# Moving the last batches' residual-bias add and causal masking of the exponentials from GpSimd to VectorE in the attention phase

A Trainium2 kernel in raw Bass, reviewed for correctness before it was run.

## The reference

~~~python
import numpy as np
import jax
import jax.numpy as jnp
def _softmax(x, axis=-1):
    return jax.nn.softmax(x, axis=axis)
def _gelu(x):
    return jax.nn.gelu(x, approximate=True)
def _silu(x):
    return jax.nn.silu(x)
def _sigmoid(x):
    return jax.nn.sigmoid(x)
def _layernorm(x, axis=-1, eps=1e-05):
    m = jnp.mean(x, axis=axis, keepdims=True)
    v = jnp.var(x, axis=axis, keepdims=True)
    return (x - m) / jnp.sqrt(v + eps)
def _scatter_add(tgt, idx, src, axis=0):
    return tgt.at[idx].add(src)
def _segment_sum(src, seg, n):
    return jax.ops.segment_sum(src, seg, n)
kernel_name = 'mk_seq_postln_d1_jaxref_r8_2d77d4'
def setup_inputs(seed: int=0):
    np.random.seed(seed)
    _w = jnp.asarray
    def _L0_attn_setup():
        import jax, jax.numpy as jnp
        import numpy as np
        import math
        DIM = 128
        NUM_HEADS = 16
        HEAD_DIM = DIM // NUM_HEADS
        B, S = (2, 256)
        key = jax.random.key(seed)
        ks = jax.random.split(key, 9)
        sc = 0.02
        return {'x': jax.random.normal(ks[0], (B, S, DIM), jnp.float32), 'Wq': jax.random.normal(ks[1], (DIM, DIM), jnp.float32) * sc, 'bq': jax.random.normal(ks[2], (DIM,), jnp.float32) * sc, 'Wk': jax.random.normal(ks[3], (DIM, DIM), jnp.float32) * sc, 'bk': jax.random.normal(ks[4], (DIM,), jnp.float32) * sc, 'Wv': jax.random.normal(ks[5], (DIM, DIM), jnp.float32) * sc, 'bv': jax.random.normal(ks[6], (DIM,), jnp.float32) * sc, 'Wo': jax.random.normal(ks[7], (DIM, DIM), jnp.float32) * sc, 'bo': jax.random.normal(ks[8], (DIM,), jnp.float32) * sc}
    _L0_attn_in = _L0_attn_setup()
    def _L0_ffn_setup():
        import jax, jax.numpy as jnp
        import numpy as np
        HIDDEN = 128
        FFN = 512
        NUM_EXPERTS = 8
        TOP_K = 2
        BATCH, SEQ = (2, 256)
        key = jax.random.key(seed)
        ks = jax.random.split(key, 6)
        s_h = 1.0 / np.sqrt(HIDDEN)
        s_f = 1.0 / np.sqrt(FFN)
        return {'hidden_states': jax.random.normal(ks[0], (BATCH, SEQ, HIDDEN), jnp.float32), 'gate_w': jax.random.uniform(ks[1], (HIDDEN, NUM_EXPERTS), jnp.float32, -s_h, s_h), 'gate_b': jax.random.uniform(ks[2], (NUM_EXPERTS,), jnp.float32, -s_h, s_h), 'w1': jax.random.uniform(ks[3], (NUM_EXPERTS, HIDDEN, FFN), jnp.float32, -s_h, s_h), 'w3': jax.random.uniform(ks[4], (NUM_EXPERTS, HIDDEN, FFN), jnp.float32, -s_h, s_h), 'w2': jax.random.uniform(ks[5], (NUM_EXPERTS, FFN, HIDDEN), jnp.float32, -s_f, s_f)}
    _L0_ffn_in = _L0_ffn_setup()
    _d = {'L0_attn_x': _L0_attn_in['x'], 'L0_attn_Wq': _L0_attn_in['Wq'], 'L0_attn_bq': _L0_attn_in['bq'], 'L0_attn_Wk': _L0_attn_in['Wk'], 'L0_attn_bk': _L0_attn_in['bk'], 'L0_attn_Wv': _L0_attn_in['Wv'], 'L0_attn_bv': _L0_attn_in['bv'], 'L0_attn_Wo': _L0_attn_in['Wo'], 'L0_attn_bo': _L0_attn_in['bo'], 'L0_ffn_gate_w': _L0_ffn_in['gate_w'], 'L0_ffn_gate_b': _L0_ffn_in['gate_b'], 'L0_ffn_w1': _L0_ffn_in['w1'], 'L0_ffn_w3': _L0_ffn_in['w3'], 'L0_ffn_w2': _L0_ffn_in['w2']}
    _x0 = _d['L0_attn_x']
    _d['L0_attn_x'] = jax.random.normal(jax.random.fold_in(jax.random.key(seed), 1), (16, 512, 128), dtype=_x0.dtype)
    del _x0
    return _d
def reference(L0_attn_x, L0_attn_Wq, L0_attn_bq, L0_attn_Wk, L0_attn_bk, L0_attn_Wv, L0_attn_bv, L0_attn_Wo, L0_attn_bo, L0_ffn_gate_w, L0_ffn_gate_b, L0_ffn_w1, L0_ffn_w3, L0_ffn_w2):
    def _L0_attn_ref(x, Wq, bq, Wk, bk, Wv, bv, Wo, bo):
        import jax, jax.numpy as jnp
        import numpy as np
        import math
        DIM = 128
        NUM_HEADS = 16
        HEAD_DIM = DIM // NUM_HEADS
        B, S = (2, 256)
        b, s, d = x.shape
        h, hd = (NUM_HEADS, HEAD_DIM)
        def split_heads(t):
            return t.reshape(b, s, h, hd).transpose(0, 2, 1, 3)
        q = split_heads(x @ Wq + bq)
        k = split_heads(x @ Wk + bk)
        v = split_heads(x @ Wv + bv)
        scores = jnp.einsum('bhqd,bhkd->bhqk', q, k) / math.sqrt(hd)
        causal = jnp.tril(jnp.ones((s, s), dtype=bool))
        scores = jnp.where(causal[None, None], scores, jnp.asarray(-10000.0, scores.dtype))
        probs = jax.nn.softmax(scores, axis=-1)
        ctx = jnp.einsum('bhqk,bhkd->bhqd', probs, v)
        ctx = ctx.transpose(0, 2, 1, 3).reshape(b, s, d)
        return ctx @ Wo + bo
    def _L0_ffn_ref(hidden_states, gate_w, gate_b, w1, w3, w2):
        import jax, jax.numpy as jnp
        import numpy as np
        HIDDEN = 128
        FFN = 512
        NUM_EXPERTS = 8
        TOP_K = 2
        BATCH, SEQ = (2, 256)
        B, S, D = hidden_states.shape
        T = B * S
        x = hidden_states.reshape(T, D)
        logits = x @ gate_w + gate_b
        probs = jax.nn.softmax(logits.astype(jnp.float32), axis=-1)
        top_w, top_idx = jax.lax.top_k(probs, TOP_K)
        top_w = top_w / jnp.sum(top_w, axis=-1, keepdims=True)
        combine = jnp.zeros((T, NUM_EXPERTS), jnp.float32)
        combine = combine.at[jnp.arange(T)[:, None], top_idx].set(top_w)
        combine = combine.astype(x.dtype)
        h = jax.nn.silu(jnp.einsum('td,edf->tef', x, w1)) * jnp.einsum('td,edf->tef', x, w3)
        out_e = jnp.einsum('tef,efd->ted', h, w2)
        out = jnp.einsum('ted,te->td', out_e, combine)
        return out.reshape(B, S, D)
    x = L0_attn_x
    x = _layernorm(x + _L0_attn_ref(x, L0_attn_Wq, L0_attn_bq, L0_attn_Wk, L0_attn_bk, L0_attn_Wv, L0_attn_bv, L0_attn_Wo, L0_attn_bo), axis=-1)
    x = _layernorm(x + _L0_ffn_ref(x, L0_ffn_gate_w, L0_ffn_gate_b, L0_ffn_w1, L0_ffn_w3, L0_ffn_w2), axis=-1)
    return x
_drawn_inputs = setup_inputs
def setup_inputs(seed=0):
    import zlib
    import numpy as np
    out = dict(_drawn_inputs(seed))
    spreads = {}
    factors = {'L0_attn_Wq': 8.0,
     'L0_attn_bq': 8.0,
     'L0_attn_Wk': 8.0,
     'L0_attn_bk': 64.0,
     'L0_attn_Wv': 7.865,
     'L0_attn_bv': 8.0,
     'L0_attn_Wo': 6.326,
     'L0_ffn_gate_b': 3.279,
     'L0_attn_bo': 4.217}
    for name, (base, spread) in spreads.items():
        noise = np.random.default_rng([zlib.crc32(name.encode()), seed]).standard_normal(out[name].shape)
        drawn = base * np.exp(spread * noise) if base else spread * noise
        out[name] = jnp.asarray(drawn.astype(out[name].dtype))
    for name, factor in factors.items():
        out[name] = (out[name] * factor).astype(out[name].dtype)
    return out
~~~

## The kernel before

This version passed the check below.

Parts that the change does not touch are left out, as marked.

~~~python
from contextlib import ExitStack
import concourse.bass as bass
from concourse import mybir
F32 = mybir.dt.float32
F32R = mybir.dt.float32r
BF16 = mybir.dt.bfloat16
I32 = mybir.dt.int32
ALU = mybir.AluOpType
ACT = mybir.ActivationFunctionType
AX = mybir.AxisListType
P = 128
D = 128
H = 16
HD = D // H
S = 512
NT = S // P
EPS = 1e-5
SCALE = float(HD) ** -0.5
MASKED = -1.0e30
ONES_16 = 1.0 + 0x3F80 / 2**23
PARTS = 3
SPLIT_ROWS = PARTS * PARTS * HD
STACK = SPLIT_ROWS + PARTS
PAIR = 2
LAG = 12
HALF = H // 2
GROUP = 4
NG = H // GROUP
DIAG, LONG, SHORT = S, S, S // 2
HEAD_P = DIAG + LONG + SHORT
E = 8
TOP_K = 2
FF = 512
FC = FF // P
PERIOD = 6
FIRST_STEPS = 8
ROUTING_STEPS = {-1: (0,), 0: (1, 2), 1: (3, 4), 2: (5, 6), 3: (7, 8), 4: (9,), 5: (10,), 6: (11, 12), 7: (13, 14)}
TILES_STEP, RANKS_STEP = 4, 6
CG = 4
ZERO_COLS = 8 * D
ROUTING_SLOTS = {0: (0,), 1: (1, 2), 2: (3, 4), 3: (5, 6), 4: (7, 8), 6: (10,), 8: (12,), 9: (13,), 10: (14,)}
SCATTER_SLOT = 10
SCATTERS = ((2, 1), (2, 1), (2, 1), (1, 1), (1, 1))
UPPER_STEPS = {(0, 12 + n): (2 * n, 2 * n + 1) for n in range(4)} | {(1, n): (8 + n,) for n in range(8)}
LOWER_STEPS = {(0, 14 + n): (2 * n, 2 * n + 1) for n in range(2)} | {(1, n): (4 + n,) for n in range(12)}
SUM_COL = HD
MISC = [
# ... lines 48 to 51 left out
LATE = 5
class Turn:
    def __init__(self, j, c, B, steady=False):
        self.j, self.c, self.B, self.steady = j, c, B, steady
    def has(self, k):
        return k is not None if self.steady else self.among(self.c, k)
    def among(self, c, k):
        return c == self.B - 3 if k is None else 0 <= c + k < self.B
    def batch(self, k):
        return self.j * 2 + (self.c + (k or 0))
    def parity(self, k):
# ... lines 63 to 67 left out
    def misc_count(self, name):
        n = 0
        for i in range(-1, self.c + 1):
            for _, other, k in MISC:
                if self.among(i, k):
                    n += 1
                if i == self.c and other == name:
                    return self.j * (2 * sum(k is not None for _, _, k in MISC)) + n
def turns(eng, B, body):
    first = 3
    pairs = (B - 3 - first) // 2
# ... lines 79 to 87 left out
class Routing:
    def __init__(self, nc, ctx, a, logits, x1, B):
# ... lines 90 to 96 left out
        def sb(name, shape, dt=F32):
            return ctx.enter_context(nc.sbuf_tensor(name, shape, dt))
        def sem(name):
            return ctx.enter_context(nc.semaphore(name))
        self.x_slots, self.y_slots = (
            [nc.dram_tensor(f"{name}{c}", [n * P, D], F32, kind="Internal").ap() for c, n in enumerate(self.blocks)]
# ... lines 103 to 161 left out
    def constants(self, pool):
        pool.iota(self.iota_i[:], [[-1, E]], base=E, channel_multiplier=0).then_inc(self.iota_made, 1)
        pool.iota(self.block_i[:], [[1, max(self.blocks)]], base=0, channel_multiplier=0).then_inc(self.iota_made, 1)
        pool.memset(self.earlier[:], 1.0).then_inc(self.made, 1)
        pool.memset(self.ones16[:], 1.0).then_inc(self.made, 1)
        pool.memset(self.ones_row[:], 1.0).then_inc(self.made, 1)
        pool.wait_ge(self.made, 3)
        pool.affine_select(out=self.earlier[:], in_=self.earlier[:], compare_op=ALU.is_ge, fill=0.0, base=-1,
                           pattern=[[1, P]], channel_multiplier=-1).then_inc(self.made, 1)
    def scatter(self, pool, c, count=None):
        t0, n = self.chunks[c]
# ... lines 173 to 186 left out
    def count_tiles(self, pe, c, bank):
        n = self.chunks[c][1]
        pe.wait_ge(self.made, 4)
        pe.wait_ge(self.chosen_made, c + 1)
        return pe.matmul(bank[:, 0:n * E], self.ones16[:], self.chosen[:, 0:n, :].rearrange("p n e -> p (n e)"), start=True, stop=True)
# ... lines 192 to 195 left out
    def vector(self, dve, c, stage, bank=None, read=None, value=None):
# ... lines 197 to 238 left out
        elif stage == 7:
            link(v.tensor_tensor(one_hot2, ranks, per_tile(first_rank), ALU.is_equal))
            v.tensor_tensor(self.chosen[:, 0:n, :], one_hot1, one_hot2, ALU.add).then_inc(self.chosen_made, 1)
        elif stage == 8:
            link(v.tensor_tensor(total, prob1, prob2, ALU.add))
# ... lines 244 to 261 left out
        elif stage == 11:
            v.tensor_tensor(match, bank[:, 0:n * E].rearrange("p (n e) -> p n e", e=E), ends_t.rearrange("p e n -> p n e"),
                            ALU.add).then_inc(read, 1)
            dve.wait_ge(read, value)
        elif stage in (12, 13):
            k = stage - 12
            link(v.tensor_tensor(prob, match, (one_hot1, one_hot2)[k], ALU.mult))
            link(v.tensor_reduce(first_rank, prob, AX.X, ALU.add))
            v.tensor_copy(self.slot[k][:, t0:t0 + n], first_rank).then_inc(self.slots_made, 1)
            dve.wait_ge(self.slots_made, TOP_K * c + k + 1)
        elif stage == 14:
            e_of, by = self.block_e[:, 0:nb], self.block_no[:, 0:nb]
            link(v.tensor_scalar(e_of, by, ends[0:1, 0:1], None, ALU.is_ge))
            for e in range(1, E - 1):
                link(v.scalar_tensor_tensor(out=e_of, in0=by, scalar=ends[0:1, e:e + 1], in1=e_of, op0=ALU.is_ge, op1=ALU.add))
            v.tensor_scalar(self.w_offset[:, self.first_block[c]:self.first_block[c] + nb], e_of, float(FF), None,
                            ALU.mult).then_inc(self.offsets_made, 1)
def attention(nc, ctx, a, x1, logits, arena, both_probs, routing, B):
    def sb(name, shape, dt=F32):
        return ctx.enter_context(nc.sbuf_tensor(name, shape, dt))
    def sem(name):
        return ctx.enter_context(nc.semaphore(name))
    stack_cols = H * S
    def stack(parity, which):
        n = stack_cols // 2
        at = (2 * parity + which) * n
        return arena[:, at:at + n].bitcast(BF16).rearrange("p (h t) -> p h t", h=H)
    q_stack = [stack(p, 0) for p in range(2)]
    k_stack = [stack(p, 1) for p in range(2)]
    wq, wk, wv, wo = (sb(n, [P, D]) for n in ("wq", "wk", "wv", "wo"))
    qk_bias = sb("qk_bias", [P, 2])
    v_bias = sb("v_bias", [P, D])
    o_bias = sb("o_bias", [P, D])
    gate_w = sb("gate_w", [P, 8])
    gate_bias = sb("gate_bias", [P, NT, 8])
    ident = sb("ident", [P, P])
    ident16 = sb("ident16", [P, P], BF16)
    above = sb("above", [P, NT, P], BF16)
    x_t = [sb(f"x_t{p}", [P, S]) for p in range(2)]
    qk = sb("qk", [P, 2, S])
    rest = sb("rest", [P, 2, S])
    part = [sb(f"part{n}", [P, 2, S], BF16) for n in range(PARTS)]
    v_aug = [sb(f"v_aug{p}", [P, NT, H, 16]) for p in range(2)]
    row_max = sb("row_max", [P, 2, NT, HALF])
    off_max = sb("off_max", [P, 2, NT - 1, HALF])
    max_rest = sb("max_rest", [P, NT, HALF])
    max_part = sb("max_part", [P, 2, NT, PARTS, HALF], BF16)
    max_rows = [sb(f"max_rows{h}", [PARTS * HALF, S], BF16) for h in range(2)]
    probs = [both_probs[:, p * GROUP * HEAD_P:(p + 1) * GROUP * HEAD_P] for p in range(2)]
    def probs_of(g, first, count):
        strip = lambda at, width: probs[g % 2][:, GROUP * at + first * width:GROUP * at + (first + count) * width]
        return strip(0, DIAG), strip(DIAG, LONG), strip(DIAG + LONG, SHORT)
    ctx_t = [sb(f"ctx_t{p}", [P, NG, S]) for p in range(2)]
    inv_sum = sb("inv_sum", [P, H])
    res = sb("res", [P, NT, D])
    stats = sb("stats", [P, NT, 6])
    mean_var = sb("mean_var", [P, NT, 2])
# ... lines 319 to 327 left out
    def bank(name):
        return ctx.enter_context(nc.psum_tensor(name, [P, S], F32))
# ... lines 330 to 334 left out
    consts_loaded = sem("consts_loaded")
    made = sem("made")
    ones_made = sem("ones_made")
    x_t_loaded = [sem(f"x_t_loaded{p}") for p in range(2)]
# ... lines 339 to 348 left out
    m_taken = sem("m_taken")
    masked = sem("masked")
    parts_written = [sem(f"parts_written{p}") for p in range(2)]
    part1_made = sem("part1_made")
# ... lines 353 to 358 left out
    max_copied = sem("max_copied")
    x_plus_made = sem("x_plus_made")
    sums_inverted = sem("sums_inverted")
    x1_kept = sem("x1_kept")
    stats_made = sem("stats_made")
    mean_made = sem("mean_made")
    rstd_made = sem("rstd_made")
    var_eps_made = sem("var_eps_made")
    mean_negated = sem("mean_negated")
    shift_made = sem("shift_made")
    normed = sem("normed")
    FIRST_CONSTS = ((wq, a["wq"]), (qk_bias, a["qk_bias"]), (wk, a["wk"]))
    CONSTS = ((wv, a["wv"]), (wo, a["wo"]), (v_bias, a["v_bias"]),
              (o_bias, a["o_bias"]), (gate_w, a["gate_w"]), (gate_bias, a["gate_bias"]))
    scratch = nc.dram_tensor("parts", [2, 2, PARTS, HD, H, S], BF16, kind="Internal").ap()
    STACK_COPIES = [(q_stack, 0, PARTS * c, 0, PARTS) for c in range(PARTS)]
    for c in range(PARTS):
        STACK_COPIES.append((k_stack, 1, PARTS * c, c, PARTS - c))
        if c:
            STACK_COPIES.append((k_stack, 1, PARTS * (c + 1) - c, 0, c))
    M16 = m_bank[:, 0:S // 2].bitcast(BF16)
    def wait_stacks(eng, t, k, half):
        eng.wait_ge(stacked[t.parity(k)][half], 16 * len(STACK_COPIES) * (t.half(k) + 1))
    def find_rest(eng, t):
        eng.wait_ge(part1_made, t.batch(1) + 1)
        eng.tensor_tensor(rest[:], qk[:], part[0][:], ALU.subtract).then_inc(rest_made, 1)
    def find_last_part(eng, t):
        eng.wait_ge(part2_made, t.batch(1) + 1)
        eng.tensor_tensor(part[2][:], rest[:], part[1][:], ALU.subtract).then_inc(part3_made, 1)
    zeros = probs[1][:, 0:ZERO_COLS]
    ONES_FIRST, ONES = 1, 6
    with nc.Block() as block:
        @block.sync
        def _(sp):
            def body(t):
                if t.c in (B, B + 1):
                    sp.wait_ge(t_ready[2], (H // PAIR) * (t.c - 1))
                    routing.load_weights(sp, arena, t.c - B)
                if t.has(1):
                    if t.has(-1):
                        sp.wait_ge(m_ready, t.before().misc_count("v"))
                    sp.dma_start(x_t[t.parity(1)][:], a["x_t"][t.batch(1)]).then_inc(x_t_loaded[t.parity(1)], 16)
                if not t.steady and t.c == -1:
                    for tile, src in FIRST_CONSTS:
                        sp.dma_start(tile[:], src).then_inc(first_consts_loaded, 16)
                    for tile, src in CONSTS:
                        sp.dma_start(tile[:], src).then_inc(consts_loaded, 16)
                if not t.steady and t.c in (-1, 0):
                    sp.wait_ge(ones_made, ONES_FIRST if t.c == -1 else ONES)
                if not t.steady and t.c == 0:
                    routing.zero_slots(sp, zeros)
                if t.has(1):
# ... lines 411 to 415 left out
                    for n, part_made in enumerate((part1_made, part2_made, part3_made)):
                        sp.wait_ge(part_made, t.batch(1) + 1)
                        for which in range(2):
                            sp.dma_start(scratch[par, which, n].rearrange("d h t -> h d t"),
                                         part[n][:, which, :]).then_inc(parts_written[par], 16)
                    sp.wait_ge(parts_written[par], 16 * 2 * PARTS * (t.half(1) + 1))
                    for half in range(2):
                        if t.has(-1):
                            sp.wait_ge(t_ready[2], (H // PAIR) * t.batch(-1) + (half + 1) * (HALF // PAIR))
                        for stacks, which, row, first, parts in STACK_COPIES:
                            heads = slice(half * HALF, (half + 1) * HALF)
                            sp.dma_start(
                                stacks[par][HD * row:HD * (row + parts), heads, :],
                                scratch[par, which, first:first + parts, :, heads, :].rearrange("n d h t -> (n d) h t"),
                            ).then_inc(stacked[par][half], 16)
                if t.has(-2):
                    sp.wait_ge(normed, NT * (t.batch(-2) + 1))
                    sp.dma_start(x1[:, bass.ds(NT * t.batch(-2), NT), :], x1_now[:]).then_inc(x1_kept, 16)
                if t.has(-1):
                    sp.dma_start(res[:], a["x_rows"][t.batch(-1)]).then_inc(x_rows_loaded, 16)
            turns(sp, B, body)
            sp.wait_ge(x1_kept, 16 * B)
        @block.gpsimd
        def _(pool):
            routing.constants(pool)
            pool.memset(ident[:], 0.0).then_inc(made, 1)
            pool.memset(ident16[:], 0.0).then_inc(made, 1)
            pool.memset(above[:], 0.0).then_inc(made, 1)
            pool.memset(eps_col[:], EPS).then_inc(made, 1)
            pool.memset(minus_half[:], -0.5).then_inc(made, 1)
            pool.memset(minus_one[:], -1.0).then_inc(made, 1)
            pool.wait_ge(made, 6)
            for tile in (ident, ident16):
                pool.affine_select(out=tile[:], in_=tile[:], compare_op=ALU.not_equal, fill=1.0, base=0,
                                   pattern=[[-1, P]], channel_multiplier=1).then_inc(made, 1)
            pool.affine_select(out=above[:], in_=above[:], compare_op=ALU.is_ge, fill=MASKED, base=0,
                               pattern=[[0, NT], [-1, P]], channel_multiplier=1).then_inc(made, 1)
            def mask(t, k, h):
                pool.wait_ge(t_taken[0], H * t.batch(k) + h + 1)
                diagonal, _, _ = probs_of(h // GROUP, h % GROUP - 1, PAIR)
                blocks = diagonal.rearrange("p (b c) -> p b c", c=P)
                pool.nop(nofuse=True)
                pool.affine_select(out=blocks, in_=blocks, compare_op=ALU.is_ge, fill=0.0, base=0,
                                   pattern=[[0, PAIR * NT], [1, P]], channel_multiplier=-1).then_inc(masked, 1)
            def body(t):
                for s in range(H):
                    h, k = ((s - LAG) % H, 0 if s >= LAG else -1)
                    if (t.c, s) == (B - 3, SCATTER_SLOT):
                        pool.wait_ge(x1_kept, 16 * (B - LATE))
                    if not t.steady and (t.c, s) >= (B - 3, SCATTER_SLOT):
                        routing.scatter(pool, 0, SCATTERS[t.c - (B - 3)][s % 2])
                    if s == 1 and t.has(-2):
                        pool.wait_ge(x_rows_loaded, 16 * (t.batch(-2) + 1))
                        pool.tensor_tensor(res[:], res[:], o_bias[:].rearrange("p (o d) -> p o d", o=1).to_broadcast([P, NT, D]),
                                           ALU.add).then_inc(x_plus_made, 1)
                    if s == 4 and t.has(1) and t.has(0):
                        find_rest(pool, t)
                    if s == 7 and t.has(1) and t.has(0):
                        find_last_part(pool, t)
                    if s == 11 and t.has(-2):
                        pool.wait_ge(mean_made, NT * (t.batch(-2) + 1))
                        if t.has(-3):
                            pool.wait_ge(normed, NT * (t.batch(-3) + 1))
                        pool.tensor_tensor(var_eps[:], mean_var[:, :, 1], eps_col[:], ALU.add).then_inc(var_eps_made, 1)
                        pool.wait_ge(var_eps_made, t.batch(-2) + 1)
                        pool.tensor_tensor(shift[:], mean_var[:, :, 0], minus_one[:], ALU.mult).then_inc(mean_negated, 1)
                        pool.tensor_tensor(rstd[:], var_eps[:], minus_half[:], ALU.pow).then_inc(rstd_made, 1)
                        pool.wait_ge(mean_negated, t.batch(-2) + 1)
                        pool.wait_ge(rstd_made, t.batch(-2) + 1)
                        pool.tensor_tensor(shift[:], shift[:], rstd[:], ALU.mult).then_inc(shift_made, 1)
                    if h % PAIR == 1 and t.has(k):
                        mask(t, k, h)
            pool.wait_ge(consts_loaded, 16 * len(CONSTS))
            pool.wait_ge(made, 9)
            turns(pool, B, body)
            routing.scatter(pool, 0)
        @block.tensor
        def _(pe):
            pe.wait_ge(first_consts_loaded, 16 * len(FIRST_CONSTS))
            def scores(t, h):
                par, b = t.parity(0), t.batch(0)
                first = not t.steady and t.c == 0 and h == 0
                if h % HALF == 0:
                    wait_stacks(pe, t, 0, h // HALF)
                q, k = q_stack[par][0:SPLIT_ROWS, h, :], k_stack[par][0:SPLIT_ROWS, h, :]
                def product(bank, at, n, first, blocks):
                    return pe.matmul(bank[:, at:at + blocks * P], q[:, n * P:(n + 1) * P], k[:, first * P:(first + blocks) * P],
                                     start=True, stop=True)
                if not first:
                    pe.wait_ge(s_taken[0], H * b + h)
                for n in range(NT):
                    pe.matmul(s_bank[0][:, n * P:(n + 1) * P], q[:, n * P:(n + 1) * P], k[:, n * P:(n + 1) * P],
                              start=(n == 0), stop=False, skip_group_check=True)
                pe.matmul(s_bank[0][:], ident16[:], above[:].rearrange("p n c -> p (n c)"), start=False, stop=True,
                          skip_group_check=True).then_inc(s_ready[0], 1)
                if not first:
                    pe.wait_ge(s_taken[1], H * b + h)
                product(s_bank[1], 0, 3, 0, 3)
                product(s_bank[1], 3 * P, 1, 0, 1).then_inc(s_ready[1], 1)
                if h % PAIR == 0:
                    if not first:
                        pe.wait_ge(s_taken[2], HALF * b + h // PAIR)
                    product(s_bank[2], 0, 2, 0, 2)
                else:
                    product(s_bank[2], SHORT, 2, 0, 2).then_inc(s_ready[2], 1)
            def scores_t(t, kk, h):
                par, b = t.parity(kk), t.batch(kk)
                first = not t.steady and t.c + kk == 0 and h == 0
                if h % HALF == 0:
                    pe.wait_ge(max_stacked[h // HALF], 16 * (b + 1))
                q, k = q_stack[par][0:STACK, h, :], k_stack[par][0:STACK, h, :]
                def product(bank, at, n, first, blocks):
                    return pe.matmul(bank[:, at:at + blocks * P], k[:, n * P:(n + 1) * P], q[:, first * P:(first + blocks) * P],
                                     start=True, stop=True)
                if not first:
                    pe.wait_ge(t_taken[0], H * b + h)
                for n in range(NT):
                    mm = product(t_bank[0], n * P, n, n, 1)
                mm.then_inc(t_ready[0], 1)
                if not first:
                    pe.wait_ge(t_taken[1], H * b + h)
                product(t_bank[1], 0, 0, 1, 3)
                product(t_bank[1], 3 * P, 2, 3, 1).then_inc(t_ready[1], 1)
                if h % PAIR == 0:
                    if not first:
                        pe.wait_ge(t_taken[2], HALF * b + h // PAIR)
                    product(t_bank[2], 0, 1, 2, 2)
                else:
                    product(t_bank[2], SHORT, 1, 2, 2).then_inc(t_ready[2], 1)
            def context(t, g, piece):
                b = t.batch(-1)
                if piece == 0:
                    pe.wait_ge(t_taken[1], H * b + GROUP * (g + 1))
                    pe.wait_ge(t_taken[2], (H // PAIR) * b + (GROUP // PAIR) * (g + 1))
                    if g > 0 or t.has(-2):
                        pe.wait_ge(c_taken, NG * b + g)
                    if g == 0:
                        pe.wait_ge(m_taken, t.before().misc_count("v"))
                if piece == 2:
                    pe.wait_ge(masked, (H // PAIR) * b + (GROUP // PAIR) * (g + 1))
                diagonal, long, short = probs_of(g, 0, GROUP)
                runs = [[(long, LONG, 0, 0, 1, 3)],
# ... lines 558 to 596 left out
                elif name == "turn":
                    for n in range(NT):
                        mm = pe.transpose(m_bank[:, n * P:(n + 1) * P], ctx_n[:, n, :], ident[:])
                elif name == "out":
                    for n in range(NT):
                        mm = pe.matmul(m_bank[:, n * D:(n + 1) * D], turned[:, n * P:(n + 1) * P], wo[:],
                                       start=True, stop=True)
                elif name == "xturn":
                    pe.wait_ge(normed, NT * (b + 1))
                    for n in range(NT):
                        mm = pe.transpose(m_bank[:, n * P:(n + 1) * P], x1_now[:, n, :], ident[:])
                elif name == "gate":
                    for n in range(NT):
                        mm = pe.matmul(m_bank[:, n * 8:(n + 1) * 8], turned[:, n * P:(n + 1) * P], gate_w[:],
                                       start=True, stop=True)
                mm.then_inc(m_ready, 1)
            def body(t):
                if not t.steady and t.c == 0:
                    pe.wait_ge(made, 9)
                    pe.wait_ge(consts_loaded, 16 * len(CONSTS))
                    pe.wait_ge(ones_made, ONES)
                for s in range(H):
                    if t.has(0):
                        scores(t, s)
                    kk = 0 if s >= LAG else -1
                    if t.has(kk):
                        scores_t(t, kk, (s - LAG) % H)
                    if s % GROUP > 0 and t.has(-1):
                        context(t, s // GROUP, s % GROUP - 1)
                    for slot, name, k in MISC:
                        if slot == s and t.has(k):
                            misc(t, name, k)
            turns(pe, B, body)
        @block.scalar
        def _(act):
            def exps(t, kk, h):
                b = t.batch(kk)
                diagonal, long, _ = probs_of(h // GROUP, h % GROUP, 1)
                if not t.steady and t.c + kk == 0 and h == GROUP:
                    act.wait_ge(routing.zeroed, 16 * routing.N_ZERO)
                if h % GROUP == 0 and (t.steady or NG * (t.c + kk) + h // GROUP >= 2):
                    act.wait_ge(c_ready, NG * b + h // GROUP - 1)
                act.wait_ge(t_ready[0], H * b + h + 1)
                act.activation(diagonal, t_bank[0][:], ACT.Exp, scale=SCALE).then_inc(t_taken[0], 1)
                act.wait_ge(t_ready[1], H * b + h + 1)
                act.activation(long, t_bank[1][:], ACT.Exp, scale=SCALE).then_inc(t_taken[1], 1)
                if h % PAIR == 1:
                    _, _, short = probs_of(h // GROUP, h % GROUP - 1, PAIR)
                    act.wait_ge(t_ready[2], HALF * b + h // PAIR + 1)
                    act.activation(short, t_bank[2][:], ACT.Exp, scale=SCALE).then_inc(t_taken[2], 1)
            def misc(t, name, k):
                count = t.misc_count(name)
                b = t.batch(k)
                if name in ("q", "k"):
                    which = int(name == "k")
# ... lines 652 to 683 left out
            def keep_context(t, k, g):
                act.wait_ge(c_ready, NG * t.batch(k) + g + 1)
                if g == 0 and t.has(-3):
                    act.wait_ge(m_taken, t.before().misc_count("ctx3"))
                act.activation(ctx_t[t.parity(k)][:, g, :], c_bank[:], ACT.Copy).then_inc(c_taken, 1)
            def body(t):
                for s in range(H):
# ... lines 691 to 705 left out
                    if s == 6 and t.has(1):
                        act.wait_ge(rest_made, t.batch(1) + 1)
                        act.activation(part[1][:], rest[:], ACT.Copy).then_inc(part2_made, 1)
                    if s == 13 and t.has(-2):
# ... lines 710 to 716 left out
        def _(dve):
# ... lines 718 to 721 left out
            def maxima(t, h):
# ... lines 723 to 733 left out
                if h % PAIR == 1:
                    dve.wait_ge(s_ready[2], HALF * b + h // PAIR + 1)
                    nc.vector.tensor_reduce(off_max[:, half, 1, hh - 1:hh + 1],
                                            s_bank[2][:].rearrange("p (h c) -> p h c", h=PAIR), AX.X,
# ... lines 738 to 740 left out
            def split_maxima(t, half):
# ... lines 742 to 748 left out
                dve.wait_ge(s_taken[1], H * b + (half + 1) * HALF)
                dve.wait_ge(s_taken[2], HALF * b + (half + 1) * (HALF // PAIR))
                step = 4 * (2 * b + half)
                nc.vector.tensor_tensor(m[:, 1:NT], m[:, 1:NT], off_max[:, half], ALU.max).then_inc(max_step, 1)
# ... lines 753 to 761 left out
            def misc(t, name, k):
# ... lines 763 to 770 left out
                elif name == "v":
                    dve.wait_ge(m_ready, count)
                    if t.steady or t.c + k >= 2:
                        dve.wait_ge(c_ready, NG * (b - 1))
                    for n in range(NT):
                        add = nc.vector.tensor_tensor(
                            v_aug[t.parity(k)][:, n, :, 0:HD], m_bank[:, n * D:(n + 1) * D].rearrange("p (h d) -> p h d", d=HD),
                            v_bias[:].rearrange("p (h d) -> p h d", d=HD), ALU.add)
                    add.then_inc(m_taken, 1)
                elif name[:3] == "ctx":
                    n = int(name[-1])
# ... lines 782 to 787 left out
                    dve.wait_ge(sums_inverted, NT * b + n + 1)
                    nc.vector.tensor_tensor(ctx_n[:, n, :].rearrange("p (h d) -> p h d", h=H), strips[:, :, 0:HD],
                                            inv_sum[:].rearrange("p (h o) -> p h o", o=1).to_broadcast([P, H, HD]),
                                            ALU.mult).then_inc(m_taken, 1)
                elif name == "out":
                    dve.wait_ge(m_ready, count)
                    dve.wait_ge(x_plus_made, b + 1)
                    nc.vector.tensor_tensor(res[:].rearrange("p n d -> p (n d)"), m_bank[:],
                                            res[:].rearrange("p n d -> p (n d)"), ALU.add).then_inc(m_taken, 1)
                    dve.wait_ge(m_taken, count)
                    nc.vector.bn_stats(stats[:, 0, :], res[:, 0, :]).then_inc(stats_made, 1)
                    for n in range(1, NT):
                        nc.vector.bn_stats(stats[:, n, :], res[:, n, :]).then_inc(stats_made, 1)
                elif name == "gate":
                    dve.wait_ge(m_ready, count)
                    nc.vector.tensor_tensor(logits[:, bass.ds(b * NT, NT), :],
                                            m_bank[:, 0:NT * 8].rearrange("p (n e) -> p n e", n=NT), gate_bias[:],
                                            ALU.add).then_inc(m_taken, 1)
            def moments(t):
                b = t.batch(-2)
                if t.has(-3):
                    dve.wait_ge(shift_made, b)
                for n in range(NT):
                    dve.wait_ge(stats_made, NT * b + n + 1)
                    dve.nop(nofuse=True)
                    nc.vector.bn_aggr(mean_var[:, n, :], stats[:, n, :]).then_inc(mean_made, 1)
            def body(t):
                for s in range(H):
                    if (t.c, s) == (-1, 2):
                        for p in range(2):
                            nc.vector.memset(v_aug[p][:], 1.0).then_inc(ones_made, 1)
                        nc.vector.memset(c_bank[:], 0.0).then_inc(ones_made, 1)
                        nc.vector.memset(zeros, 0.0).then_inc(ones_made, 1)
                    if (t.c, s) == (-1, 4):
                        find_rest(nc.vector, t)
                    if (t.c, s) == (-1, 7):
                        find_last_part(nc.vector, t)
                        ones_below(1)
                        dve.wait_ge(ones_made, ONES)
                        dve.wait_ge(consts_loaded, 16 * len(CONSTS))
                    for slot, name, k in MISC:
                        if slot == s - 1 and t.has(k):
                            misc(t, name, k)
                    if s == 11 and t.has(-2):
                        moments(t)
                    for n in LOWER_STEPS.get((t.c - B, s), ()):
                        routing.lower(dve, arena, both_probs, n)
                    if t.has(0):
                        maxima(t, s)
                    if t.has(None):
                        for stage in ROUTING_SLOTS.get(s, ()):
                            routing.vector(dve, 0, stage)
            turns(dve, B, body)
class Step:
    def __init__(self, j, c, n, late, period=2, chunk=None):
        self.j, self.c, self.n, self.late, self.period, self.of = j, c, n, late, period, chunk
        self.steady = chunk is not None
    def has(self, k):
        return self.steady or 0 <= self.c + k < self.n
    def block(self, k=0):
        return self.j * self.period + (self.c + k)
    def chunk(self, k):
        return self.of if self.steady else int(self.c + k >= self.late)
    def rows(self, k):
# ... lines 852 to 856 left out
    def later(self, k, n):
        return self.steady or self.c + k >= n
def steps(eng, n, late, body, beside=None, turns=None):
    for c in range(-1, FIRST_STEPS):
        body(Step(0, c, n, late))
    pairs = (late - 2 - FIRST_STEPS) // 2
    with eng.Fori(0, pairs) as j:
        for c in (FIRST_STEPS, FIRST_STEPS + 1):
            body(Step(j, c, n, late, chunk=0))
# ... lines 866 to 883 left out
def experts(nc, ctx, x1, arena, probs, routing, out):
    def sb(name, shape, dt=F32):
        return ctx.enter_context(nc.sbuf_tensor(name, shape, dt))
    def sem(name):
        return ctx.enter_context(nc.semaphore(name))
# ... lines 889 to 910 left out
    def bank(name):
        return ctx.enter_context(nc.psum_tensor(name, [P, S], F32))
# ... lines 913 to 947 left out
    def is_number(j, n):
        return isinstance(j, int) and j == n
    def y_all_stored(eng, block):
        for p in range(2):
            eng.wait_ge(y_stored[p], 16 * ((block - p + 1) // 2))
    with nc.Block() as block:
        @block.sync
# ... lines 955 to 987 left out
        def _(pool):
            pool.memset(ident[:], 0.0).then_inc(made, 1)
            pool.memset(minus_half[:], -0.5).then_inc(made, 1)
            pool.wait_ge(made, 2)
            pool.affine_select(out=ident[:], in_=ident[:], compare_op=ALU.not_equal, fill=1.0, base=0,
                               pattern=[[-1, P]], channel_multiplier=1).then_inc(made, 1)
            routing.scatter(pool, 1)
            def scale(g):
# ... lines 996 to 1015 left out
        def _(dve):
# ... lines 1017 to 1038 left out
            def combine(j, p, half):
# ... lines 1040 to 1043 left out
                for n in members:
                    tile = g * CG + n
                    v.scalar_tensor_tensor(out=part_sum[:, n, :], in0=picks[p][:, n, 0, :], scalar=weight[0][:, bass.ds(tile, 1)],
                                           in1=x1[:, tile, :], op0=ALU.mult, op1=ALU.add).then_inc(sum_step, 1)
                for n in members:
                    tile = g * CG + n
                    dve.wait_ge(sum_step, tile + 1)
                    v.scalar_tensor_tensor(out=total_sum[p][:, n, :], in0=picks[p][:, n, 1, :], scalar=weight[1][:, bass.ds(tile, 1)],
                                           in1=part_sum[:, n, :], op0=ALU.mult, op1=ALU.add).then_inc(summed, 1)
                for n in members:
                    dve.wait_ge(summed, g * CG + n + 1)
# ... lines 1055 to 1059 left out
                if half == 1:
                    dve.wait_ge(mean_made, CG * (g + 1))
                    v.tensor_scalar(var_eps[p][:], mean_var[p][:, :, 1], EPS, None, ALU.add).then_inc(var_eps_made, 1)
            def normalise(j, p, former):
                g = j * 2 + p
# ... lines 1065 to 1112 left out
        def _(pe):
            pe.wait_ge(made, 3)
            pe.wait_ge(routing.offsets_made, 1)
            pe.wait_ge(routing.lower_made, 2 * E)
# ... lines 1117 to 1160 left out
def build(nc, a, out, B):
    with ExitStack() as ctx:
        x1 = ctx.enter_context(nc.sbuf_tensor("x1", [P, NT * B, D], F32))
        logits = ctx.enter_context(nc.sbuf_tensor("logits", [P, NT * B, E], F32))
        arena = ctx.enter_context(nc.sbuf_tensor("arena", [P, 2 * H * S], F32))
        probs = ctx.enter_context(nc.sbuf_tensor("probs", [P, 2 * GROUP * HEAD_P], F32))
# ... lines 1167 to 1171 left out
def kernel(**inputs):
# ... lines 1173 to 1176 left out
    B = w["x"].shape[0]
# ... lines 1178 to 1189 left out
    a = {name[3:]: nc.dram_tensor(name, v.shape, mybir.dt.from_np(v.dtype), kind="ExternalInput").ap()
         for name, v in layouts.items()}
    out = nc.dram_tensor("out", [B * S, D], F32, kind="ExternalOutput").ap()
# ... lines 1193 to 1196 left out
~~~

## The change

Near the end of the attention phase GpSimd also issues the routing scatters, so its masking and bias work delays the pipeline's tail. The change hands VectorE, which has no row maxima left to find there, the output-bias add of the last two batches and the diagonal masking of the last batch's remaining heads. VectorE masks by taking the minimum with a small constant tile `keep`, which holds 3.0e38 where a probability stays and 0 where it must vanish. Counts on `made` rise to cover the two new set-up instructions.

~~~diff
--- before.py
+++ after.py
@@ -17,8 +17,9 @@
 EPS = 1e-5
 SCALE = float(HD) ** -0.5
 MASKED = -1.0e30
 ONES_16 = 1.0 + 0x3F80 / 2**23
+KEPT = 3.0e38
 PARTS = 3
 SPLIT_ROWS = PARTS * PARTS * HD
 STACK = SPLIT_ROWS + PARTS
 PAIR = 2
@@ -295,8 +296,9 @@
     gate_w = sb("gate_w", [P, 8])
     gate_bias = sb("gate_bias", [P, NT, 8])
     ident = sb("ident", [P, P])
     ident16 = sb("ident16", [P, P], BF16)
+    keep = sb("keep", [P, P], BF16)
     above = sb("above", [P, NT, P], BF16)
     x_t = [sb(f"x_t{p}", [P, S]) for p in range(2)]
     qk = sb("qk", [P, 2, S])
     rest = sb("rest", [P, 2, S])
@@ -378,8 +380,12 @@
             STACK_COPIES.append((k_stack, 1, PARTS * (c + 1) - c, 0, c))
     M16 = m_bank[:, 0:S // 2].bitcast(BF16)
     def wait_stacks(eng, t, k, half):
         eng.wait_ge(stacked[t.parity(k)][half], 16 * len(STACK_COPIES) * (t.half(k) + 1))
+    def add_bias(eng, t):
+        eng.wait_ge(x_rows_loaded, 16 * (t.batch(-2) + 1))
+        eng.tensor_tensor(res[:], res[:], o_bias[:].rearrange("p (o d) -> p o d", o=1).to_broadcast([P, NT, D]),
+                          ALU.add).then_inc(x_plus_made, 1)
     def find_rest(eng, t):
         eng.wait_ge(part1_made, t.batch(1) + 1)
         eng.tensor_tensor(rest[:], qk[:], part[0][:], ALU.subtract).then_inc(rest_made, 1)
     def find_last_part(eng, t):
@@ -443,9 +449,12 @@
             pool.memset(above[:], 0.0).then_inc(made, 1)
             pool.memset(eps_col[:], EPS).then_inc(made, 1)
             pool.memset(minus_half[:], -0.5).then_inc(made, 1)
             pool.memset(minus_one[:], -1.0).then_inc(made, 1)
-            pool.wait_ge(made, 6)
+            pool.memset(keep[:], KEPT).then_inc(made, 1)
+            pool.wait_ge(made, 7)
+            pool.affine_select(out=keep[:], in_=keep[:], compare_op=ALU.is_ge, fill=0.0, base=0,
+                               pattern=[[1, P]], channel_multiplier=-1).then_inc(made, 1)
             for tile in (ident, ident16):
                 pool.affine_select(out=tile[:], in_=tile[:], compare_op=ALU.not_equal, fill=1.0, base=0,
                                    pattern=[[-1, P]], channel_multiplier=1).then_inc(made, 1)
             pool.affine_select(out=above[:], in_=above[:], compare_op=ALU.is_ge, fill=MASKED, base=0,
@@ -463,12 +472,10 @@
                     if (t.c, s) == (B - 3, SCATTER_SLOT):
                         pool.wait_ge(x1_kept, 16 * (B - LATE))
                     if not t.steady and (t.c, s) >= (B - 3, SCATTER_SLOT):
                         routing.scatter(pool, 0, SCATTERS[t.c - (B - 3)][s % 2])
-                    if s == 1 and t.has(-2):
-                        pool.wait_ge(x_rows_loaded, 16 * (t.batch(-2) + 1))
-                        pool.tensor_tensor(res[:], res[:], o_bias[:].rearrange("p (o d) -> p o d", o=1).to_broadcast([P, NT, D]),
-                                           ALU.add).then_inc(x_plus_made, 1)
+                    if s == 1 and t.has(-2) and (t.steady or t.c < B):
+                        add_bias(pool, t)
                     if s == 4 and t.has(1) and t.has(0):
                         find_rest(pool, t)
                     if s == 7 and t.has(1) and t.has(0):
                         find_last_part(pool, t)
@@ -482,12 +489,12 @@
                         pool.tensor_tensor(rstd[:], var_eps[:], minus_half[:], ALU.pow).then_inc(rstd_made, 1)
                         pool.wait_ge(mean_negated, t.batch(-2) + 1)
                         pool.wait_ge(rstd_made, t.batch(-2) + 1)
                         pool.tensor_tensor(shift[:], shift[:], rstd[:], ALU.mult).then_inc(shift_made, 1)
-                    if h % PAIR == 1 and t.has(k):
+                    if h % PAIR == 1 and t.has(k) and t.c != B:
                         mask(t, k, h)
             pool.wait_ge(consts_loaded, 16 * len(CONSTS))
-            pool.wait_ge(made, 9)
+            pool.wait_ge(made, 11)
             turns(pool, B, body)
             routing.scatter(pool, 0)
         @block.tensor
         def _(pe):
@@ -611,9 +618,9 @@
                                        start=True, stop=True)
                 mm.then_inc(m_ready, 1)
             def body(t):
                 if not t.steady and t.c == 0:
-                    pe.wait_ge(made, 9)
+                    pe.wait_ge(made, 11)
                     pe.wait_ge(consts_loaded, 16 * len(CONSTS))
                     pe.wait_ge(ones_made, ONES)
                 for s in range(H):
                     if t.has(0):
@@ -802,8 +809,14 @@
                     dve.wait_ge(m_ready, count)
                     nc.vector.tensor_tensor(logits[:, bass.ds(b * NT, NT), :],
                                             m_bank[:, 0:NT * 8].rearrange("p (n e) -> p n e", n=NT), gate_bias[:],
                                             ALU.add).then_inc(m_taken, 1)
+            def mask_last(h):
+                dve.wait_ge(t_taken[0], H * (B - 1) + h + 1)
+                diagonal, _, _ = probs_of(h // GROUP, h % GROUP - 1, PAIR)
+                blocks = diagonal.rearrange("p (b c) -> p b c", c=P)
+                kept = keep[:].rearrange("p (o c) -> p o c", o=1).to_broadcast([P, PAIR * NT, P])
+                nc.vector.tensor_tensor(blocks, blocks, kept, ALU.min).then_inc(masked, 1)
             def moments(t):
                 b = t.batch(-2)
                 if t.has(-3):
                     dve.wait_ge(shift_made, b)
@@ -829,8 +842,12 @@
                         if slot == s - 1 and t.has(k):
                             misc(t, name, k)
                     if s == 11 and t.has(-2):
                         moments(t)
+                    if not t.steady and t.c >= B and s == 1:
+                        add_bias(nc.vector, t)
+                    if t.c == B and s < LAG and (s - LAG) % PAIR == 1:
+                        mask_last((s - LAG) % H)
                     for n in LOWER_STEPS.get((t.c - B, s), ()):
                         routing.lower(dve, arena, both_probs, n)
                     if t.has(0):
                         maxima(t, s)
~~~

## The check

The check is the build for the chip, then a run in the instruction-level simulator with its race detector on. The run must end, and the outputs must be finite and agree with the reference within bounds. The ways it can end:

A. it passes
B. a data race: two accesses to the same memory (SBUF, PSUM or DRAM) that nothing orders, a PSUM bank conflict among them
C. a semaphore race: a wait that different increments can meet, or an increment or clear that is not ordered with a wait and can change what the wait sees
D. deadlock or hang: instructions wait on each other for ever, whether the build finds the cycle, the simulator stops, or the run times out
E. NaN or inf turns up in an output or on the way
F. wrong values: finite, but they differ from the reference by more than the check allows
G. a read of memory that was never written or still holds another tile's data, or an access out of bounds
H. the build refuses the kernel: no space, an operand or instruction that the hardware rules do not allow, or a check of the builder such as low-precision accumulation
I. the chip stops the program with an error

## The review, before the run

With B = 16 the final unrolled turns are c = 13 to 17. VectorE takes `add_bias` at c = 16 and 17 (batches 14 and 15). It takes `mask_last` at c = 16 for odd s below 12, which is heads 5, 7, 9, 11, 13 and 15 of batch 15. GpSimd keeps heads 1 and 3 of batch 15, at c = 15, s = 13 and 15.

**`masked`, the riskiest place.** It had one incrementing engine and now has two. PE waits in `context`, piece 2: `pe.wait_ge(masked, (H // PAIR) * b + (GROUP // PAIR) * (g + 1))`. For batch 15 the thresholds are 122, 124, 126 and 128. GpSimd brings the count to 120 through batch 14, then 121 (head 1) and 122 (head 3). VectorE adds six, so the total of 128 is right.

The order of the increments is not fixed:
- `mask_last(5)` runs at c = 16, s = 1 and waits only for `t_taken[0] >= 246`, which is ACT's exponential of head 5.
- That exponential writes `probs[1]`. Its group's guard, at head 4, is `c_ready >= NG*15 + 0`, the end of batch 14, so it does not need group 0 of batch 15.
- PE issues `scores_t` for head 5 at s = 1 and reaches the wait for 122 only at s = 3. `scores_t` for head 6 already needs head 5's exponential taken, so that exponential cannot depend on the wait for 122.
- VectorE's `add_bias` just before waits on `x_rows_loaded`. This traces back to `normed` of batch 13 and to GpSimd's shift at c = 15, s = 11, before both of GpSimd's remaining masks.
- PE's earlier wait for 120 covers GpSimd only through batch 14.

No shown path leads from GpSimd's mask of head 3 to VectorE's mask of head 5, and the same holds for head 7 at s = 3. With GpSimd delayed by `routing.scatter` on every step, 121 from head 1 plus one from head 5 makes 122. PE could then read the diagonals of heads 2 and 3 in `probs[0]` while GpSimd still has to zero them. A favourable schedule does not remove the ambiguity, since the wait can be met by different increments. From head 9 on the order is safe: exponentials of group 2 need `c_ready >= 61`, behind PE's wait.

**`x_plus_made`** also gains a second engine, but is ordered. VectorE's "out" for batch 13 waits for 14 before VectorE increments to 15 and 16.

**`res`.** SP reloads it after `normed`, and `add_bias` waits for 16 × 15 and 16 × 16. "out" waits on `x_plus_made`. `o_bias` is covered by VectorE's early `consts_loaded` wait. Safe.

**`made`.** Seven memsets and four selects give 11. GpSimd waits for 7 before selecting, and PE and GpSimd wait for 11. VectorE never waits on `made` for `keep`, but PE's wait at c = 0 reaches it through `t_ready` and `t_taken`.

**Deadlock.** VectorE serves the misc of slot s-1 before `mask_last` at s. PE issues `scores_t` at s before its context work. Head 15 is masked at s = 11, and PE needs it at s = 15. No cycle is visible.

**Shapes and layout.** `blocks` and `kept` are both [128, 8, 128]. The select keeps c - p >= 0, as the old mask did. An fp32 operand mixed with bf16 already occurs in `find_rest`. Both inputs start at partition 0.

**Numerics.** 3.0e38 is finite in bf16. `min` leaves kept probabilities alone and turns even an infinite discarded exponential into 0.

**Space.** `keep` costs 256 bytes per partition. The shown tensors plus estimates approach 200 KiB and the routing buffers are hidden, so a small risk remains.

The least trusted place is the `.then_inc(masked, 1)` in `mask_last`, for heads 5 and 7.

A 14%, B 12%, C 62%, D 2%, E 1%, F 3%, G 1%, H 4%, I 1%.

Forecast: C.

## The result

The version failed with a semaphore race.

~~~text
SemaphoreRace: PE (I-5230) waits for semaphore $144 masked >= 122, which can be met by Pool (I-979) (incremented it to 121), Pool (I-991) (incremented it to 122) and also by Pool (I-979) (incremented it to 121), DVE (I-8365) (incremented it to 123): on hardware the wait may pass after either.
~~~

## The repair

A later version passed the same check. Against the failing version:

~~~diff
--- before.py
+++ after.py
@@ -806,18 +806,19 @@
                     for n in range(1, NT):
                         nc.vector.bn_stats(stats[:, n, :], res[:, n, :]).then_inc(stats_made, 1)
                 elif name == "gate":
                     dve.wait_ge(m_ready, count)
                     nc.vector.tensor_tensor(logits[:, bass.ds(b * NT, NT), :],
                                             m_bank[:, 0:NT * 8].rearrange("p (n e) -> p n e", n=NT), gate_bias[:],
                                             ALU.add).then_inc(m_taken, 1)
             def mask_last(h):
                 dve.wait_ge(t_taken[0], H * (B - 1) + h + 1)
+                dve.wait_ge(masked, (H * (B - 1) + h) // PAIR)
                 diagonal, _, _ = probs_of(h // GROUP, h % GROUP - 1, PAIR)
                 blocks = diagonal.rearrange("p (b c) -> p b c", c=P)
                 kept = keep[:].rearrange("p (o c) -> p o c", o=1).to_broadcast([P, PAIR * NT, P])
                 nc.vector.tensor_tensor(blocks, blocks, kept, ALU.min).then_inc(masked, 1)
             def moments(t):
                 b = t.batch(-2)
                 if t.has(-3):
                     dve.wait_ge(shift_made, b)
                 for n in range(NT):
~~~

## Why

**The fault.** `masked` had one incrementing engine before the change. The change gave it a second. GpSimd skips turn `B` (`if h % PAIR == 1 and t.has(k) and t.c != B:`), and `mask_last` on VectorE ends in `.then_inc(masked, 1)`. Nothing orders VectorE's first increment after GpSimd's last one.

**The arithmetic.** The input has 16 batches, so the last is b = 15. Each batch adds H // PAIR = 8, so `masked` stands at 120 when the masking of batch 15 begins.
- GpSimd masks head 1 (turn 15, s = 13) and head 3 (turn 15, s = 15), for 121 and 122.
- VectorE masks heads 5, 7, 9, 11, 13 and 15 (turn 16, s = 1, 3, ..., 11). The total is 128.
- For group 0, PE waits for 8·15 + 2·1 = 122 at turn 16, s = 3, which is meant to say that heads 1 and 3 are masked.

`mask_last(5)` is held by `dve.wait_ge(t_taken[0], H * (B - 1) + h + 1)`, which is 246. That increment comes from ScalarE's exponential of head 5. The exponential needs PE's scores of head 5 and, from its group's start at head 4, `c_ready` of 60, the contexts through batch 14. Neither leads back to GpSimd's mask of head 3. Between its two masks GpSimd also runs two scatter calls, at s = 14 and s = 15.

So 120 + head 1 + head 3 and 120 + head 1 + head 5 both reach 122. These are the two sets in the message: Pool I-979 with Pool I-991, or Pool I-979 with DVE I-8365. The figure "incremented it to 123" shows that in the simulated run VectorE came third, the harmless order. The checker objects because nothing enforces it.

**The repair.** One added line, `dve.wait_ge(masked, (H * (B - 1) + h) // PAIR)`. For h = 5 it is 245 // 2 = 122. VectorE has added nothing yet, so only GpSimd's masks can bring the count there, and PE's wait for 122 can no longer count a VectorE increment. For h = 7 to 15 the values are 123 to 127, each met by VectorE's own preceding mask. From 122 on, VectorE is the only incrementing engine, so PE's 124, 126 and 128 each have one meaning.

This cures the fault. VectorE may be held until GpSimd has masked head 3, but the order becomes real on any timing. That only the wait at h = 5 is needed follows from VectorE's queue being in order; a version with that wait alone is not run.

`keep`, `KEPT`, the `min`, the `made` counts of 7 and 11, and `add_bias` on VectorE are unchanged in the passing version, so none of them had to change for the check to pass.

**Not settled.** The tool prints one alternative set. By the lines shown, heads 5 and 7 together might also stand in for both GpSimd masks, but lines left out could order that. The repair excludes it either way. Whether the repaired tail is slower is not shown.

## On a chip

Yes, it could: the Trainium skill's architecture page says the engines run in parallel and synchronise only through semaphores, so if GpSimd is late with head 3, PE can pass its wait and read the diagonals of heads 2 and 3 of batch 15 before the later keys are zeroed, giving wrong context. This rests on that page and the code; the simulated run had the harmless order, and whether chip timing ever reaches the other one is not shown.

## The review in hindsight

The review was right. The deciding step was to stop at the correct total of 128 and ask which increments can make up 122: "121 from head 1 plus one from head 5 makes 122." It also traced what `mask_last(5)` depends on and found no path from GpSimd's mask of head 3. This is the pair of sets the tool printed.

One step is weak: "From head 9 on the order is safe: exponentials of group 2 need `c_ready >= 61`, behind PE's wait." `c_ready` of 61 follows PE's wait for 122, but that wait is the one just shown to be ambiguous. If it passed on heads 1 and 5, GpSimd's mask of head 3 could still be outstanding when head 9 is masked. Heads 1, 5, 7 and 9 would then make 124. So the argument for head 9 on does not hold while the first wait is ambiguous. This did not affect the forecast.

## What to carry to other kernels

When part of an engine's work moves to another engine and keeps its `.then_inc` on the same semaphore, a correct total is not enough. For each wait threshold, list every set of increments that can reach it, and look for a chain that puts the old engine's last increment before the new engine's first. If there is none, one order to consider is the one in the repair here: the new engine waits for the old engine's final count before its first increment. Check then that the old engine can reach that count without the new engine's later work, and go through every threshold again. A run in which the order came out well does not close the question.
